# A change to a kernel

A Trainium2 kernel in raw Bass. Each change is traced through the code before it is run; then its result is given, and at the end why.

## The inputs

From the reference program:

~~~python
kernel_name = 'mk_flamingo_gated_d1_seqx_r4_e96f7a'
~~~

The reference program's inputs, by name, type and shape:

~~~text
x: float32 [16, 256, 256]
ctx_1024: float32 [16, 256, 256]
mask_BxSxS2_if1: int32 [16, 256, 256]
g_xattn: float32 [1]
g_ffn: float32 [1]
L0_xattn_Wq: float32 [256, 256]
L0_xattn_bq: float32 [256]
L0_xattn_Wk: float32 [256, 256]
L0_xattn_bk: float32 [256]
L0_xattn_Wv: float32 [256, 256]
L0_xattn_bv: float32 [256]
L0_xattn_Wo: float32 [256, 256]
L0_xattn_bo: float32 [256]
L0_ffn_rhs: float32 [256, 256]
~~~

## The kernel

This version passes the check below. Parts that the changes do not touch are left out, as marked.

~~~python
import numpy as np
import concourse.bass as bass
from concourse import mybir
from contextlib import ExitStack
F32 = mybir.dt.float32
F32R = mybir.dt.float32r
BF16 = mybir.dt.bfloat16
I32 = mybir.dt.int32
ACT = mybir.ActivationFunctionType
ALU = mybir.AluOpType
AXX = mybir.AxisListType.X
B, S, D, H = 16, 256, 256, 16
R = D // H
P = 128
T = S // P
DH = D // P
RING = 3
STACK = 4 * R
ZERO_TO = 96
# ... lines 20 to 26 stand in the diff
QMAX = 127.0
AMIN = 1e-12
MAGIC = 1.5 * 2.0 ** 23
NEG = -(2.0 ** 60)
SCALE = 1.0 / float(np.sqrt(R))
def build(nc, x, ctx, mask, g_x, g_f, wq, bq, wk, bk, wv, bv, wo, bo, rhs, out, den_scratch):
    with ExitStack() as stack:
# ... lines 34 to 39 left out
        ident = sb("ident", [P, P])
        neg_ident = sb("neg_ident", [P, T, T, P], BF16)
        ones = sb("ones", [P, P])
        neg_magic = sb("neg_magic", [P, 1])
        neg_half = sb("neg_half", [P, T])
# ... lines 45 to 48 left out
        q_bias = sb("q_bias", [P, 2])
        k_bias = sb("k_bias", [P, 2])
# ... lines 51 to 55 left out
        gates = sb("gates", [P, 2])
        gate_row = sb("gate_row", [1, 2])
        x_in = sb("x_in", [P, T, D])
        ctx_in = sb("ctx_in", [P, T, D])
        mask_in = sb("mask_in", [P, T, S], I32)
        stats = sb("stats", [P, T, 6])
        moments = sb("moments", [P, T, 2])
        var_eps = sb("var_eps", [P, T])
        neg_mean = sb("neg_mean", [P, T])
        rstd = sb("rstd", [P, T])
        shift = sb("shift", [P, T])
        xn = sb("xn", [P, T, D])
        xt = sb("xt", [P, DH, S])
        ct = sb("ct", [P, DH, S])
        q_hi = sb("q_hi", [P, 2, S], F32R)
        q_lo = sb("q_lo", [P, 2, S], F32R)
        k_hi = sb("k_hi", [P, 2, S], F32R)
        k_lo = sb("k_lo", [P, 2, S], F32R)
        qs = [sb(f"q_stack{i}", [P, H, S], F32R) for i in range(RING)]
        ks = [sb(f"k_stack{i}", [P, H, S], F32R) for i in range(RING)]
        va = [sb(f"v_ones{i}", [P, T, H, R + 1]) for i in range(RING)]
        zeros = [sb(f"mask_zero{i}", [P, T, S], BF16) for i in range(RING)]
        any_zero = sb("any_zero", [P, RING])
        flag = sb("flag", [1, 1])
        flag_each = sb("flag_each", [1, RING])
        neg_max = [sb(f"neg_max{i}", [P, T, H]) for i in range(RING)]
        max_row = sb("max_row", [H, S], F32R)
        probs = sb("probs", [P, PROBS, T, S])
        attn_strips = [sb(f"attn_strips{i}", [P, H // G, S]) for i in range(RING)]
        x_res = sb("x_res", [P, T, D])
# ... lines 86 to 89 left out
        x2 = sb("x2", [P, T, D])
# ... lines 91 to 100 left out
        y_q = sb("y_q", [P, DH, S], BF16)
# ... lines 102 to 104 left out
        pv = pb("pv", [P, 2, S])
        work_a = pb("work_a", [P, 2, S])
        work_c = pb("work_c", [P, 2, S])
# ... lines 108 to 111 left out
        WQ, WK, WV, WO, WR, WOP, RT = range(7)
        names = """weights_loaded rows_loaded stacks_filled const_ready pool_prep pe_prep act_prep dve_prep
# ... lines 114 to 118 left out
            s2_done probs_ready pv_done strips_ready
            den_inverted attn_ready o_projected x2_ready stats2_done moments2_done ln2_ready
            rstd2_done shift2_done y_ready amax_done scale_done inv_done rounded
            y_transposed yq_ready ffn_done ffn_scaled res_ready flag_counted""".split()
        sm = {n: sem(n) for n in names}
        q_stacked = [sem(f"q_stacked{i}") for i in range(RING)]
        k_stacked = [sem(f"k_stacked{i}") for i in range(RING)]
# ... lines 126 to 129 left out
        def count(b, per, plus=0):
            k, c = b
            return k * (RING * per) + (c * per + plus)
        def bank(b, h):
            return (b[1] * H + h) % S1_BANKS
        def late(b, n):
            return (b[0], b[1] + n)
        def ring(b):
            return b[1] % RING
        def turn(b, per):
            return b[0] * per + (b[1] // RING + 1) * per
        def index(b):
            return b[0] * RING + b[1]
        def first(b):
            return isinstance(b[0], int) and b[0] * RING + b[1] == 0
        def below(b, n):
            return isinstance(b[0], int) and b[0] * RING + b[1] < n
        def is_static(b):
            return isinstance(b[0], int)
        def run(engine, step):
            for i in range(-3, 3):
                step((0, i))
            rounds = (B - 6) // RING
            with engine.Fori(0, rounds) as k:
                for i in range(3, 3 + RING):
                    step((k, i))
            for i in range(3 + RING * rounds, B + 2):
                step((0, i))
        def plain(engine):
            engine.wait_ge(sm["weights_loaded"], 80)
        def held(engine, value):
            return value if isinstance(value, int) else engine.snap(value)
        def live(b):
            return not is_static(b) or 0 <= index(b) < B
        block = stack.enter_context(nc.Block())
        @block.sync
        def _(sp):
            for n, w in ((WQ, wq), (WK, wk), (WV, wv), (WO, wo), (WR, rhs)):
                sp.dma_start(w_in[:, n], w.rearrange("(t p) d -> p t d", p=P)).then_inc(sm["weights_loaded"], 16)
            for n, w in enumerate((bq, bk, bv, bo)):
                sp.dma_start(rows[n], w.rearrange("(a n) -> a n", a=1)).then_inc(sm["rows_loaded"], 16)
            for n, w in enumerate((g_x, g_f)):
                sp.dma_start(gate_row[0:1, n:n + 1], w.rearrange("(a n) -> a n", a=1)).then_inc(sm["rows_loaded"], 16)
            def dram(a, b):
                return a[bass.ds(index(b), 1)].rearrange("a (t p) d -> p (a t) d", p=P)
            def load_x(b):
                plain(sp)
                if not first(b):
                    sp.wait_ge(sm["xn_ready"], count(b, 2))
                sp.dma_start(x_in[:], dram(x, b)).then_inc(sm["x_loaded"], 16)
            def load_x_again(b):
                plain(sp)
                if not first(b):
                    sp.wait_ge(sm["x2_ready"], count(b, 1))
                sp.dma_start(x_res[:], dram(x, b)).then_inc(sm["x_again"], 16)
            def load_ctx(b):
                plain(sp)
                if not first(b):
                    sp.wait_ge(sm["ctx_transposed"], count(b, 1))
                sp.dma_start(ctx_in[:], dram(ctx, b)).then_inc(sm["ctx_loaded"], 16)
            def load_mask(b):
                plain(sp)
                if not first(b):
                    sp.wait_ge(sm["mask_flagged"], count(b, 1))
                sp.dma_start(mask_in[:], dram(mask, b)).then_inc(sm["mask_loaded"], 16)
            def stack_parts(dst, order, hi, lo, done):
                for n, part in enumerate(order):
# ... lines 197 to 202 stand in the diff
                    sp.dma_start(den[:], attn_strips[ring(c)][R:P:32, :, :]).then_inc(sm["den_loaded"], 16)
                    for j in range(G):
# ... lines 205 to 216 stand in the diff
                    sp.dma_start(den_scratch[:, :, :].rearrange("j g s -> (j g s)").rearrange("(p q) -> p q", q=64),
                                 den_inv[:]).then_inc(sm["den_stored"], 16)
                    sp.wait_ge(sm["den_stored"], count(c, 16, 16))
                    for j in range(G):
# ... lines 221 to 236 stand in the diff
                    sp.dma_start(dram(out, f), res[:]).then_inc(sm["out_stored"], 16)
            sp.wait_ge(sm["dve_prep"], 2)
            for i in range(RING):
                for part in (ks[i], qs[i]):
                    sp.dma_start(part[STACK:ZERO_TO].bitcast(F32),
                                 res[0:ZERO_TO - STACK, 0:1].to_broadcast([ZERO_TO - STACK, H, S])).then_inc(sm["stacks_filled"], 16)
                sp.dma_start(ks[i][SHIFT_ROW:KROWS].bitcast(F32),
                             res[0:1, 1:2].to_broadcast([1, H, S])).then_inc(sm["stacks_filled"], 16)
            load_x((0, 0))
            load_ctx((0, 0))
            load_mask((0, 0))
            run(sp, step)
            sp.wait_ge(sm["out_stored"], 16 * B)
        @block.gpsimd
        def _(pool):
            pool.memset(ones[:], 1.0).then_inc(sm["pool_prep"], 1)
            pool.memset(ident[:], 0.0).then_inc(sm["pool_prep"], 1)
            pool.memset(neg_half[:], -0.5).then_inc(sm["pool_prep"], 1)
            pool.memset(neg_magic[:], -MAGIC).then_inc(sm["pool_prep"], 1)
            pool.memset(any_zero[:], 0.0).then_inc(sm["pool_prep"], 1)
            pool.memset(neg_ident[:], 0.0).then_inc(sm["pool_prep"], 1)
            pool.wait_ge(sm["pool_prep"], 6)
            pool.affine_select(out=ident[:], in_=ident[:], compare_op=ALU.not_equal, fill=1.0, base=0,
                               pattern=[[-1, P]], channel_multiplier=1).then_inc(sm["pool_prep"], 1)
            pool.wait_ge(sm["pool_prep"], 7)
            for t in range(T):
                pool.tensor_scalar(neg_ident[:, t, t], ident[:], NEG, 0.0, ALU.mult, ALU.add).then_inc(sm["const_ready"], 1)
            for i in range(RING):
# ... lines 265 to 270 stand in the diff
                    pool.wait_ge(sm["ln2_ready"], count(f, 2, 2))
                    pool.tensor_tensor(rstd2[:], var_eps2[:], neg_half[:], ALU.pow).then_inc(sm["rstd2_done"], 1)
                    one = held(pool, count(f, 1, 1))
                    pool.wait_ge(sm["rstd2_done"], one)
                    pool.tensor_tensor(shift2[:], neg_mean2[:], rstd2[:], ALU.mult).then_inc(sm["shift2_done"], 1)
                    plain(pool)
                    pool.wait_ge(sm["shift2_done"], one)
# ... lines 278 to 296 stand in the diff
                    pool.tensor_tensor(attn_t[:], attn_t[:], den_all[:], ALU.mult).then_inc(sm["attn_ready"], 1)
                if live(c):
                    pool.wait_ge(sm["x_again"], count(c, 16, 16))
                    if first(c):
                        pool.wait_ge(sm["dve_prep"], DVE_PREP_ALL)
                    for t in range(T):
                        ins = pool.tensor_tensor(x_res[:, t], x_res[:, t], out_bias[:], ALU.add)
                    ins.then_inc(sm["xb_ready"], 1)
                if live(f):
                    pool.wait_ge(sm["ffn_scaled"], count(f, 2, 2))
                    pool.tensor_tensor(res[:], res[:], x2[:], ALU.add).then_inc(sm["res_ready"], 1)
            run(pool, step)
        @block.scalar
        def _(act):
            def evacuate_heads(dst, src):
                for d in range(DH):
                    for hf in range(2):
                        act.activation(dst[:, d, hf].rearrange("p (r h) -> p r h", h=H // 2),
                                       src[:, d].rearrange("p (h f r) -> p f r h", f=2, r=R)[:, hf],
                                       ACT.Copy).then_inc(sm["act_prep"], 1)
# ... lines 317 to 319 left out
            act.activation(wv_t[:], s1[0][:], ACT.Copy).then_inc(sm["act_prep"], 1)
            act.activation(wo_t[:], s1[1][:], ACT.Copy).then_inc(sm["act_prep"], 1)
            act.activation(q_bias[:], work_c[:, 0, 0:2], ACT.Copy).then_inc(sm["act_prep"], 1)
            act.activation(k_bias[:], work_c[:, 0, 2:4], ACT.Copy).then_inc(sm["act_prep"], 1)
            act.activation(v_bias[:], work_c[:, 0, 4:6], ACT.Copy).then_inc(sm["act_prep"], 1)
            act.activation(gates[:], work_c[:, 0, 6:8], ACT.Tanh).then_inc(sm["act_prep"], 1)
            act.wait_ge(sm["pe_prep"], 2)
            act.wait_ge(sm["pool_prep"], 6)
            act.activation(rhs_q[:], work_a[:], ACT.Identity, bias=neg_magic[:, 0:1]).then_inc(sm["act_prep"], 1)
            def step(i):
                e, a, m, b, c, f = late(i, 3), late(i, 2), late(i, 1), i, late(i, -1), late(i, -2)
                def exp_head(h):
                    act.wait_ge(sm["s2_done"], count(b, H, h + 1))
                    if h % G == 0 and (h >= PROBS or not first(b)):
                        act.wait_ge(sm["pv_done"], count(b, 4, (h - PROBS) // G + 1))
                    act.activation(probs[:, h % PROBS], s2[h % 2][:], ACT.Exp, scale=SCALE).then_inc(sm["probs_ready"], 1)
                def strips(b, g):
                    act.wait_ge(sm["pv_done"], count(b, 4, g + 1))
                    if g == 0 and not below(b, RING):
# ... lines 339 to 374 stand in the diff
                        act.wait_ge(sm["ctx_transposed"], count(e, 1, 1))
                        if not first(e):
                            act.wait_ge(sm["v_projected"], count(e, 1))
                        act.activation(ct[:], work_a[:], ACT.Copy).then_inc(sm["ct_ready"], 1)
                    if n == 12 and live(e):
                        act.wait_ge(sm["x_transposed"], count(e, 1, 1))
# ... lines 381 to 396 stand in the diff
        @block.vector
        def _(dve):
            dve.memset(res[:, 0], 0.0).then_inc(sm["dve_prep"], 1)
            dve.memset(res[:, 1], 1.0).then_inc(sm["dve_prep"], 1)
            dve.memset(pv[:], 0.0).then_inc(sm["dve_prep"], 1)
            dve.wait_ge(sm["weights_loaded"], 80)
            dve.wait_ge(sm["rows_loaded"], 96)
# ... lines 404 to 418 left out
            dve.tensor_scalar(rhs_amax[:, 1], rhs_amax[:, 0], AMIN, 1.0 / QMAX, ALU.max, ALU.mult).then_inc(sm["dve_prep"], 1)
# ... lines 420 to 422 left out
            for t in range(2):
                dve.tensor_scalar(w_in[:, RT, t], s1[2][:, t], rhs_amax[:, 2, t:t + 1], MAGIC,
                                  ALU.mult, ALU.add).then_inc(sm["dve_prep"], 1)
            dve.wait_ge(sm["pool_prep"], 7)
            dve.wait_ge(sm["act_prep"], ACT_PREP_GATES)
            for t in range(2):
                dve.tensor_scalar(w_in[:, WQ, t, 0:P], ident[:], rhs_amax[:, 1, t:t + 1], None,
                                  ALU.mult).then_inc(sm["dve_prep"], 1)
                dve.tensor_scalar(w_in[:, WK, t, 0:P], ones[:], v_bias[:, t:t + 1], None,
                                  ALU.mult).then_inc(sm["dve_prep"], 1)
            dve.wait_ge(sm["pe_prep"], 3)
            dve.tensor_scalar(rhs_scale[:], work_c[:, 0], gates[:, 1:2], None, ALU.mult).then_inc(sm["dve_prep"], 1)
            dve.tensor_scalar(out_bias[:], work_c[:, 1], gates[:, 0:1], None, ALU.mult).then_inc(sm["dve_prep"], 1)
            def step(i):
                e, a, m, b, c, f = late(i, 3), late(i, 2), late(i, 1), i, late(i, -1), late(i, -2)
                def reduce_scores(b, h):
# ... lines 439 to 446 stand in the diff
                for n in range(H):
                    if n + LEAD < H and live(m):
# ... lines 449 to 462 stand in the diff
                        if not first(f):
# ... lines 464 to 470 stand in the diff
                        if not first(a):
# ... lines 472 to 510 stand in the diff
                        else:
                            dve.wait_ge(sm["stacks_filled"], 16 * 3 * RING)
# ... lines 513 to 528 stand in the diff
            pe.wait_ge(sm["const_ready"], T + RING)
            pe.wait_ge(sm["dve_prep"], DVE_PREP_PERM)
            for n, dst in ((WQ, s2[0]), (WK, s2[1]), (WV, s1[0]), (WOP, s1[1]), (WR, s1[2])):
                for t in range(2):
                    for d in range(2):
                        pe.transpose(dst[:, d, t * P:(t + 1) * P], w_in[:, n, t, d * P:(d + 1) * P], ident[:])
            for hf in range(2):
                for col, n in ((0, 0), (2, 1)):
                    pe.matmul(work_c[:, 0, col + hf:col + hf + 1],
                              ordered[n][:, hf * P:(hf + 1) * P], ones[0:1, 0:1], start=True, stop=True)
                pe.matmul(work_c[:, 0, 4 + hf:5 + hf], ordered[2][:, hf * P:(hf + 1) * P], ones[0:1, 0:1],
                          start=True, stop=True)
            pe.matmul(work_c[:, 0, 6:8], ones[0:1, :], gate_row[0:1, :], start=True, stop=True).then_inc(sm["pe_prep"], 1)
            pe.wait_ge(sm["dve_prep"], DVE_PREP_PERM + 5)
            for t in range(2):
                for d in range(2):
                    last = pe.transpose(work_a[:, d, t * P:(t + 1) * P], w_in[:, RT, t, d * P:(d + 1) * P], ident[:])
            last.then_inc(sm["pe_prep"], 1)
            pe.wait_ge(sm["dve_prep"], DVE_PREP_PERM + 9)
            pe.wait_ge(sm["act_prep"], ACT_PREP_GATES)
            for t in range(2):
                pe.matmul(work_c[:, 0, t * P:(t + 1) * P], ones[:], w_in[:, WQ, t, 0:P], start=True, stop=True)
            for t in range(2):
                pe.matmul(work_c[:, 1], w_in[:, WK, t, 0:P], wo_t[:, t], start=(t == 0), stop=False)
            pe.matmul(work_c[:, 1], ones[0:1, :], rows[3], start=False, stop=True).then_inc(sm["pe_prep"], 1)
            pe.wait_ge(sm["dve_prep"], DVE_PREP_ALL)
            pe.wait_ge(sm["act_prep"], ACT_PREP_ALL)
            pe.wait_ge(sm["stacks_filled"], 16 * 3 * RING)
            def step(i):
                e, a, m, b, c, f = late(i, 3), late(i, 2), late(i, 1), i, late(i, -1), late(i, -2)
                def scores_by_key(h, masked):
                    if h == 0:
                        pe.wait_ge(sm["shift_stacked"], count(b, 16, 16))
                    if h >= 2 or not first(b):
                        pe.wait_ge(sm["probs_ready"], count(b, H, h - 1))
                    q, k, z = qs[ring(b)], ks[ring(b)], zeros[ring(b)]
                    for kt in range(T):
                        last = pe.matmul(s2[h % 2][:, kt], k[0:KROWS, h, kt * P:(kt + 1) * P],
                                         q[0:KROWS, h, :], start=True, stop=not masked)
                        if masked:
                            for qt in range(T):
                                last = pe.matmul(s2[h % 2][:, kt], z[:, qt, kt * P:(kt + 1) * P],
                                                 neg_ident[:, qt], start=False, stop=(qt == T - 1))
                    last.then_inc(sm["s2_done"], 1)
                def scores_by_query(b, h, masked):
                    q, k, z = qs[ring(b)], ks[ring(b)], zeros[ring(b)]
                    if h == 0:
                        pe.wait_ge(k_stacked[ring(b)], turn(b, 64))
                        pe.wait_ge(q_stacked[ring(b)], turn(b, 64))
                    if h >= S1_BANKS or not first(b):
                        pe.wait_ge(sm["s1_reduced"], count(b, H, h + 1 - S1_BANKS))
                    for qt in range(T):
                        last = pe.matmul(s1[bank(b, h)][:, qt], q[0:ZERO_TO, h, qt * P:(qt + 1) * P],
                                         k[0:ZERO_TO, h, :], start=True, stop=not masked)
                        if masked:
                            last = pe.matmul(s1[bank(b, h)][:, qt], neg_ident[:, 0, 0], z[:, qt],
                                             start=False, stop=True)
                    last.then_inc(sm["s1_done"], 1)
                def values(b, g):
                    pe.wait_ge(sm["probs_ready"], count(b, H, G * g + G))
                    if g == 0:
                        pe.wait_ge(sm["v_ready"], count(b, 1, 1))
                    if g > 0 or not first(b):
                        pe.wait_ge(sm["strips_ready"], count(b, 4, g))
                    for kt in range(T):
                        for j in range(G):
                            last = pe.matmul(pv[32 * j:32 * j + R + 1, 0], va[ring(b)][:, kt, G * g + j],
                                             probs[:, (G * g + j) % PROBS, kt], start=(kt == 0), stop=(kt == T - 1))
                    last.then_inc(sm["pv_done"], 1)
                def transpose(dst, src, done):
                    for t in range(T):
                        for d in range(DH):
                            last = pe.transpose(dst[:, d, t * P:(t + 1) * P], src[:, t, d * P:(d + 1) * P], ident[:])
                    last.then_inc(done, 1)
                def project(dst, n, left, right):
                    for d in range(DH):
                        last = pe.matmul(dst[:, n], left(d), right(d), start=(d == 0), stop=(d == DH - 1))
                    return last
                def project_q(n):
                    if n == 0:
                        pe.wait_ge(sm["k_lo_ready"], count(a, 2, 2))
# ... lines 610 to 619 stand in the diff
                        pe.wait_ge(sm["q_lo_ready"], count(a, 2, 2))
                    return project(work_a, n, lambda d: ct[:, d, n * P:(n + 1) * P], lambda d: wv_t[:, d])
                def project_out(n):
                    if n == 0:
# ... lines 624 to 650 stand in the diff
                    for t in range(T):
                        for d in range(DH):
                            last = pe.matmul(work_c[:, t], y_q[:, d, t * P:(t + 1) * P], rhs_q[:, d],
                                             start=(d == 0), stop=(d == DH - 1))
                    last.then_inc(sm["ffn_done"], 1)
                def slots(n0, n1, masked):
                    for n in range(n0, n1):
                        if live(b):
                            scores_by_key(n, masked)
                        if n + LEAD < H and live(m):
# ... lines 661 to 689 stand in the diff
                            ffn()
                        if n == 10 and live(e):
# ... lines 692 to 712 stand in the diff
                        with pe.If(has_zero != 0):
                            slots(n0, n1, True)
                        with pe.Else():
                            slots(n0, n1, False)
# ... lines 717 to 722 stand in the diff
    import concourse.bacc as bacc
    from concourse.bass_utils import run_bass_kernel_spmd
    nc = bacc.Bacc("TRN2", target_bir_lowering=False, num_devices=1)
    order = ["x", "ctx_1024", "mask_BxSxS2_if1", "g_xattn", "g_ffn", "L0_xattn_Wq", "L0_xattn_bq", "L0_xattn_Wk",
             "L0_xattn_bk", "L0_xattn_Wv", "L0_xattn_bv", "L0_xattn_Wo", "L0_xattn_bo", "L0_ffn_rhs"]
    arrays, args = {}, []
# ... lines 729 to 733 left out
    den_scratch = nc.dram_tensor("den_scratch", (G, H // G, S), F32, kind="Internal").ap()
# ... lines 735 to 737 left out
~~~

## The check

Each version is built for the chip and then run in the instruction-level simulator with its race detector on. The run must end, and the outputs must be finite and agree with the reference within bounds. A version can fail by a data race, a semaphore race, a deadlock, NaN or inf, wrong values, a read of memory that it has not written, or a refusal by the build. The simulator fills memory that was never written with NaN and refuses most reads of bytes that still belong to an earlier tile.

## Change 1, to the kernel above

~~~diff
--- before.py
+++ after.py
@@ -20,7 +20,7 @@
 SHIFT_ROW = ZERO_TO
 KROWS = SHIFT_ROW + 1
 G = 4
-LEAD = 4
+LEAD = 3
 PROBS = 8
 S1_BANKS = 3
 EPS = 1e-5
@@ -197,6 +197,12 @@
                     sp.dma_start(dst[n * R:(n + 1) * R, :, :].bitcast(F32), (lo if part else hi)[:].bitcast(F32)).then_inc(done, 16)
             def step(i):
                 e, a, c, f = late(i, 3), late(i, 2), late(i, -1), late(i, -2)
+                if live(a):
+                    plain(sp)
+                    if not below(a, RING):
+                        sp.wait_ge(sm["s2_done"], count(late(a, -RING), H, H))
+                    sp.wait_ge(sm["k_lo_ready"], count(a, 2, 2))
+                    stack_parts(ks[ring(a)], (0, 1, 0, 1), k_hi, k_lo, k_stacked[ring(a)])
                 if live(c):
                     plain(sp)
                     sp.wait_ge(sm["strips_ready"], count(c, 4, 4))
@@ -205,12 +211,14 @@
                         at = 64 * (j % 2)
                         sp.dma_start(attn_t[at:at + 64, j // 2, :],
                                      attn_strips[ring(c)][32 * j:32 * j + R, :, :]).then_inc(sm["attn_loaded"], 16)
+                if live(c):
+                    load_x_again(c)
+                if live(late(e, 1)):
+                    load_x(late(e, 1))
                 if live(a):
                     plain(sp)
-                    sp.wait_ge(sm["k_lo_ready"], count(a, 2, 2))
-                    stack_parts(ks[ring(a)], (0, 1, 0, 1), k_hi, k_lo, k_stacked[ring(a)])
-                if live(c):
-                    load_x_again(c)
+                    sp.wait_ge(sm["q_lo_ready"], count(a, 2, 2))
+                    stack_parts(qs[ring(a)], (0, 0, 1, 1), q_hi, q_lo, q_stacked[ring(a)])
                 if live(c):
                     plain(sp)
                     sp.wait_ge(sm["den_inverted"], count(c, 1, 1))
@@ -221,16 +229,10 @@
                         at = 64 * (j % 2)
                         sp.dma_start(den_all[at:at + 64, j // 2, :],
                                      den_scratch[j].partition_broadcast(R)).then_inc(sm["den_spread"], 16)
-                if live(a):
-                    plain(sp)
-                    sp.wait_ge(sm["q_lo_ready"], count(a, 2, 2))
-                    stack_parts(qs[ring(a)], (0, 0, 1, 1), q_hi, q_lo, q_stacked[ring(a)])
                 if live(a) and live(late(a, 1)):
                     load_mask(late(a, 1))
                 if live(late(e, 1)):
                     load_ctx(late(e, 1))
-                if live(late(e, 1)):
-                    load_x(late(e, 1))
                 if live(f):
                     plain(sp)
                     sp.wait_ge(sm["res_ready"], count(f, 1, 1))
@@ -265,6 +267,19 @@
                 pool.memset(va[i][:, :, :, R:R + 1], 1.0).then_inc(sm["const_ready"], 1)
             def step(i):
                 e, c, f = late(i, 3), late(i, -1), late(i, -2)
+                if live(e):
+                    if not first(e):
+                        pool.wait_ge(sm["x_transposed"], count(e, 1))
+                    pool.wait_ge(sm["ln_ready"], count(e, 2, 2))
+                    pool.tensor_tensor(rstd[:], var_eps[:], neg_half[:], ALU.pow).then_inc(sm["rstd_done"], 1)
+                    one = held(pool, count(e, 1, 1))
+                    pool.wait_ge(sm["rstd_done"], one)
+                    pool.tensor_tensor(shift[:], neg_mean[:], rstd[:], ALU.mult).then_inc(sm["shift_done"], 1)
+                    plain(pool)
+                    pool.wait_ge(sm["shift_done"], one)
+                    for t in range(T):
+                        pool.tensor_scalar(xn[:, t], x_in[:, t], rstd[:, t:t + 1], shift[:, t:t + 1],
+                                           ALU.mult, ALU.add).then_inc(sm["xn_ready"], 1)
                 if live(f):
                     if not first(f):
                         pool.wait_ge(sm["y_transposed"], count(f, 1))
@@ -278,19 +293,6 @@
                     for t in range(T):
                         pool.tensor_scalar(y[:, t], x2[:, t], rstd2[:, t:t + 1], shift2[:, t:t + 1],
                                            ALU.mult, ALU.add).then_inc(sm["y_ready"], 1)
-                if live(e):
-                    if not first(e):
-                        pool.wait_ge(sm["x_transposed"], count(e, 1))
-                    pool.wait_ge(sm["ln_ready"], count(e, 2, 2))
-                    pool.tensor_tensor(rstd[:], var_eps[:], neg_half[:], ALU.pow).then_inc(sm["rstd_done"], 1)
-                    one = held(pool, count(e, 1, 1))
-                    pool.wait_ge(sm["rstd_done"], one)
-                    pool.tensor_tensor(shift[:], neg_mean[:], rstd[:], ALU.mult).then_inc(sm["shift_done"], 1)
-                    plain(pool)
-                    pool.wait_ge(sm["shift_done"], one)
-                    for t in range(T):
-                        pool.tensor_scalar(xn[:, t], x_in[:, t], rstd[:, t:t + 1], shift[:, t:t + 1],
-                                           ALU.mult, ALU.add).then_inc(sm["xn_ready"], 1)
                 if live(c):
                     pool.wait_ge(sm["attn_loaded"], count(c, 64, 64))
                     pool.wait_ge(sm["den_spread"], count(c, 64, 64))
@@ -339,36 +341,34 @@
                         act.wait_ge(sm["attn_loaded"], count(late(b, -RING), 64, 64))
                         act.wait_ge(sm["den_loaded"], count(late(b, -RING), 16, 16))
                     act.activation(attn_strips[ring(b)][:, g], pv[:, 0], ACT.Copy).then_inc(sm["strips_ready"], 1)
-                def round_heads(dst, bias, projected, ready, stacked):
-                    act.wait_ge(projected, count(a, 1, 1))
-                    if not first(a):
-                        act.wait_ge(stacked[ring(late(a, -1))], turn(late(a, -1), 64))
+                def round_heads(b, dst, bias, projected, ready, stacked):
+                    act.wait_ge(projected, count(b, 1, 1))
+                    if not first(b):
+                        act.wait_ge(stacked[ring(late(b, -1))], turn(late(b, -1), 64))
                     for hf in range(2):
                         act.activation(dst[:, hf], work_a[:, hf], ACT.Identity, bias=bias[:, hf:hf + 1]).then_inc(ready, 1)
                 for n in range(H):
-                    if n == 1 and live(a):
-                        round_heads(k_hi, k_bias, sm["k_projected"], sm["k_hi_ready"], k_stacked)
                     if n == 2 and live(c):
                         strips(c, 3)
-                    if n == 5 and live(a):
-                        round_heads(q_hi, q_bias, sm["q_projected"], sm["q_hi_ready"], q_stacked)
+                    if n == 4 and live(a):
+                        round_heads(a, q_hi, q_bias, sm["q_projected"], sm["q_hi_ready"], q_stacked)
                     if n == 6 and live(a):
                         act.wait_ge(sm["flag_counted"], count(a, 1, 1))
-                        act.activation(flag_each[:], work_c[0:1, 1, 0:RING], ACT.Copy,
+                        act.activation(flag_each[:], pv[0:1, 1, 0:RING], ACT.Copy,
                                        accum_out=flag[:]).then_inc(sm["flag_ready"], 1)
                     if n == 6 and live(b):
                         strips(b, 0)
-                    if n == 7 and live(f):
-                        act.wait_ge(sm["y_transposed"], count(f, 1, 1))
-                        if not first(f):
-                            act.wait_ge(sm["ffn_done"], count(f, 1))
-                        act.activation(y_q[:], work_c[:], ACT.Identity, bias=neg_magic[:, 0:1]).then_inc(sm["yq_ready"], 1)
-                    if n == 9 and live(a):
+                    if n == 8 and live(a):
                         act.wait_ge(sm["v_projected"], count(a, 1, 1))
                         if not below(a, RING):
                             act.wait_ge(sm["pv_done"], count(late(a, -RING), 4, 4))
                         act.activation(va[ring(a)][:, :, :, 0:R], work_a[:].rearrange("p t (h r) -> p t h r", r=R),
                                        ACT.Copy).then_inc(sm["v_ready"], 1)
+                    if n == 9 and live(f):
+                        act.wait_ge(sm["y_transposed"], count(f, 1, 1))
+                        if not first(f):
+                            act.wait_ge(sm["ffn_done"], count(f, 1))
+                        act.activation(y_q[:], work_c[:], ACT.Identity, bias=neg_magic[:, 0:1]).then_inc(sm["yq_ready"], 1)
                     if n == 10 and live(b):
                         strips(b, 1)
                     if n == 11 and live(e):
@@ -381,16 +381,18 @@
                         if not first(e):
                             act.wait_ge(sm["q_projected"], count(e, 1))
                         act.activation(xt[:], work_a[:], ACT.Copy).then_inc(sm["xt_ready"], 1)
-                    if n == 14 and live(m):
+                    if n == 13 and live(b):
+                        strips(b, 2)
+                    if n == 15 and live(e):
+                        round_heads(e, k_hi, k_bias, sm["k_projected"], sm["k_hi_ready"], k_stacked)
+                    if n == 15 and live(m):
                         act.wait_ge(sm["max_transposed"], count(m, 1, 1))
                         if not first(m):
                             act.wait_ge(sm["shift_stacked"], count(m, 16))
-                        act.activation(max_row[:], work_a[0:H, 0, :], ACT.Copy).then_inc(sm["max_row_ready"], 1)
+                        act.activation(max_row[:], pv[0:H, 1, :], ACT.Copy).then_inc(sm["max_row_ready"], 1)
                         act.wait_ge(sm["max_row_ready"], count(m, 1, 1))
                         act.dma_start(qs[ring(m)][SHIFT_ROW:KROWS, :, :].bitcast(F32),
                                       max_row[:].bitcast(F32)).then_inc(sm["shift_stacked"], 16)
-                    if n == 14 and live(b):
-                        strips(b, 2)
                     if live(b):
                         exp_head(n)
             run(act, step)
@@ -439,8 +441,8 @@
                     dve.wait_ge(sm["s1_done"], count(b, H, h + 1))
                     dve.tensor_reduce(neg_max[ring(b)][:, :, h:h + 1], s1[bank(b, h)][:], AXX, ALU.max,
                                       negate=True).then_inc(sm["s1_reduced"], 1)
-                def low_part(dst, hi, bias, hi_ready, ready):
-                    dve.wait_ge(hi_ready, count(a, 2, 2))
+                def low_part(b, dst, hi, bias, hi_ready, ready):
+                    dve.wait_ge(hi_ready, count(b, 2, 2))
                     for hf in range(2):
                         dve.scalar_tensor_tensor(dst[:, hf], work_a[:, hf], bias[:, hf:hf + 1],
                                                  hi[:, hf].bitcast(F32), ALU.add, ALU.subtract).then_inc(ready, 1)
@@ -449,14 +451,35 @@
                         reduce_scores(m, n + LEAD)
                     if n + LEAD >= H and live(a):
                         reduce_scores(a, n + LEAD - H)
-                    if n == 0 and live(f):
+                    if n == 0 and live(e):
+                        dve.wait_ge(sm["x_loaded"], count(e, 16, 16))
+                        if not first(e):
+                            dve.wait_ge(sm["shift_done"], count(e, 1))
+                        for t in range(T):
+                            dve.bn_stats(stats[:, t], x_in[:, t]).then_inc(sm["stats_done"], 1)
+                        dve.wait_ge(sm["stats_done"], count(e, 2, 2))
+                    if n == 1 and live(e):
+                        for t in range(T):
+                            dve.bn_aggr(moments[:, t], stats[:, t]).then_inc(sm["moments_done"], 1)
+                        dve.wait_ge(sm["moments_done"], count(e, 2, 2))
+                        dve.tensor_scalar(var_eps[:], moments[:, :, 1], EPS, None, ALU.add).then_inc(sm["ln_ready"], 1)
+                        dve.tensor_scalar(neg_mean[:], moments[:, :, 0], -1.0, None, ALU.mult).then_inc(sm["ln_ready"], 1)
+                    if n == 1 and live(f):
+                        dve.wait_ge(sm["o_projected"], count(f, 1, 1))
+                        if not first(f):
+                            dve.wait_ge(sm["res_ready"], count(f, 1))
+                            dve.wait_ge(sm["y_ready"], count(f, 2))
+                        dve.wait_ge(sm["xb_ready"], count(f, 1, 1))
+                        dve.scalar_tensor_tensor(x2[:].rearrange("p t d -> p (t d)"),
+                                                 work_c[:].rearrange("p t d -> p (t d)"), gates[:, 0:1],
+                                                 x_res[:].rearrange("p t d -> p (t d)"),
+                                                 ALU.mult, ALU.add).then_inc(sm["x2_ready"], 1)
+                    if n == 2 and live(f):
                         dve.wait_ge(sm["x2_ready"], count(f, 1, 1))
                         for t in range(T):
                             dve.bn_stats(stats2[:, t], x2[:, t]).then_inc(sm["stats2_done"], 1)
                         dve.wait_ge(sm["stats2_done"], count(f, 2, 2))
-                    if n == 1 and live(a):
-                        low_part(k_lo, k_hi, k_bias, sm["k_hi_ready"], sm["k_lo_ready"])
-                    if n == 1 and live(f):
+                    if n == 3 and live(f):
                         for t in range(T):
                             dve.bn_aggr(moments2[:, t], stats2[:, t]).then_inc(sm["moments2_done"], 1)
                         dve.wait_ge(sm["moments2_done"], count(f, 2, 2))
@@ -464,7 +487,7 @@
                             dve.wait_ge(sm["shift2_done"], count(f, 1))
                         dve.tensor_scalar(var_eps2[:], moments2[:, :, 1], EPS, None, ALU.add).then_inc(sm["ln2_ready"], 1)
                         dve.tensor_scalar(neg_mean2[:], moments2[:, :, 0], -1.0, None, ALU.mult).then_inc(sm["ln2_ready"], 1)
-                    if n == 2 and live(a):
+                    if n == 4 and live(a):
                         dve.wait_ge(sm["mask_loaded"], count(a, 16, 16))
                         if not below(a, RING):
                             dve.wait_ge(sm["s2_done"], count(late(a, -RING), H, H))
@@ -472,39 +495,26 @@
                             dve.wait_ge(sm["flag_counted"], count(a, 1))
                         dve.tensor_scalar(zeros[ring(a)][:], mask_in[:], 0.0, 0.0, ALU.is_equal, ALU.max,
                                           accum_out=any_zero[:, ring(a):ring(a) + 1]).then_inc(sm["mask_flagged"], 1)
-                    if n == 3 and live(f):
+                    if n == 5 and live(a):
+                        low_part(a, q_lo, q_hi, q_bias, sm["q_hi_ready"], sm["q_lo_ready"])
+                    if n == 6 and live(f):
                         dve.wait_ge(sm["y_ready"], count(f, 2, 2))
                         dve.tensor_reduce(amax[:], y[:], AXX, ALU.max, apply_absolute_value=True).then_inc(sm["amax_done"], 1)
                         dve.wait_ge(sm["amax_done"], count(f, 1, 1))
                         dve.tensor_scalar(row_scale[:], amax[:], AMIN, 1.0 / QMAX, ALU.max, ALU.mult).then_inc(sm["scale_done"], 1)
                         dve.wait_ge(sm["scale_done"], count(f, 1, 1))
                         dve.reciprocal(row_inv[:], row_scale[:]).then_inc(sm["inv_done"], 1)
-                    if n == 4 and live(f):
+                    if n == 7 and live(f):
                         dve.wait_ge(sm["inv_done"], count(f, 1, 1))
                         for t in range(T):
                             dve.tensor_scalar(y[:, t], y[:, t], row_inv[:, t:t + 1], MAGIC,
                                               ALU.mult, ALU.add).then_inc(sm["rounded"], 1)
-                    if n == 4 and live(c):
+                    if n == 7 and live(c):
                         dve.wait_ge(sm["den_loaded"], count(c, 16, 16))
                         if not first(c):
                             dve.wait_ge(sm["den_stored"], count(c, 16))
                         dve.reciprocal(den_inv[:], den[:]).then_inc(sm["den_inverted"], 1)
-                    if n == 5 and live(a):
-                        low_part(q_lo, q_hi, q_bias, sm["q_hi_ready"], sm["q_lo_ready"])
-                    if n == 7 and live(e):
-                        dve.wait_ge(sm["x_loaded"], count(e, 16, 16))
-                        if not first(e):
-                            dve.wait_ge(sm["shift_done"], count(e, 1))
-                        for t in range(T):
-                            dve.bn_stats(stats[:, t], x_in[:, t]).then_inc(sm["stats_done"], 1)
-                        dve.wait_ge(sm["stats_done"], count(e, 2, 2))
-                    if n == 8 and live(e):
-                        for t in range(T):
-                            dve.bn_aggr(moments[:, t], stats[:, t]).then_inc(sm["moments_done"], 1)
-                        dve.wait_ge(sm["moments_done"], count(e, 2, 2))
-                        dve.tensor_scalar(var_eps[:], moments[:, :, 1], EPS, None, ALU.add).then_inc(sm["ln_ready"], 1)
-                        dve.tensor_scalar(neg_mean[:], moments[:, :, 0], -1.0, None, ALU.mult).then_inc(sm["ln_ready"], 1)
-                    if n == 10 and live(f):
+                    if n == 11 and live(f):
                         dve.wait_ge(sm["ffn_done"], count(f, 1, 1))
                         if not first(f):
                             dve.wait_ge(sm["out_stored"], count(f, 16))
@@ -513,16 +523,8 @@
                         for t in range(T):
                             dve.scalar_tensor_tensor(res[:, t], work_c[:, t], row_scale[:, t:t + 1], rhs_scale[:],
                                                      ALU.mult, ALU.mult).then_inc(sm["ffn_scaled"], 1)
-                    if n == 15 and live(c):
-                        dve.wait_ge(sm["o_projected"], count(c, 1, 1))
-                        if not first(c):
-                            dve.wait_ge(sm["res_ready"], count(c, 1))
-                            dve.wait_ge(sm["y_ready"], count(c, 2))
-                        dve.wait_ge(sm["xb_ready"], count(c, 1, 1))
-                        dve.scalar_tensor_tensor(x2[:].rearrange("p t d -> p (t d)"),
-                                                 work_c[:].rearrange("p t d -> p (t d)"), gates[:, 0:1],
-                                                 x_res[:].rearrange("p t d -> p (t d)"),
-                                                 ALU.mult, ALU.add).then_inc(sm["x2_ready"], 1)
+                    if n == 15 and live(e):
+                        low_part(e, k_lo, k_hi, k_bias, sm["k_hi_ready"], sm["k_lo_ready"])
             run(dve, step)
         @block.tensor
         def _(pe):
@@ -610,10 +612,7 @@
                     return project(work_a, n, lambda d: wq_t[:, d, n], lambda d: xt[:, d])
                 def project_k(n):
                     if n == 0:
-                        if live(m):
-                            pe.wait_ge(sm["max_row_ready"], count(m, 1, 1))
-                        else:
-                            pe.wait_ge(sm["xt_ready"], count(e, 1, 1))
+                        pe.wait_ge(sm["xt_ready"], count(e, 1, 1))
                     return project(work_a, n, lambda d: wk_t[:, d, n], lambda d: ct[:, d])
                 def project_v(n):
                     if n == 0:
@@ -624,27 +623,23 @@
                         pe.wait_ge(sm["attn_ready"], count(c, 1, 1))
                         if live(f):
                             pe.wait_ge(sm["ffn_scaled"], count(f, 2, 2))
-                        else:
-                            pe.wait_ge(sm["flag_ready"], count(a, 1, 1))
                     return project(work_c, n, lambda d: attn_t[:, d, n * P:(n + 1) * P], lambda d: wo_t[:, d])
                 def count_zeros():
-                    if live(f):
-                        pe.wait_ge(sm["x2_ready"], count(f, 1, 1))
-                    elif not first(a):
+                    if live(b):
+                        pe.wait_ge(sm["max_row_ready"], count(b, 1, 1))
+                    if not first(a):
                         pe.wait_ge(sm["flag_ready"], count(a, 1))
                     pe.wait_ge(sm["mask_flagged"], count(a, 1, 1))
-                    pe.matmul(work_c[0:1, 1, 0:RING], ones[:, 0:1], any_zero[:], start=True, stop=True)\
+                    pe.matmul(pv[0:1, 1, 0:RING], ones[:, 0:1], any_zero[:], start=True, stop=True)\
                         .then_inc(sm["flag_counted"], 1)
                 def transpose_max():
                     pe.wait_ge(sm["s1_reduced"], count(m, H, H))
-                    if live(e):
-                        pe.wait_ge(sm["xt_ready"], count(e, 1, 1))
-                    elif live(a):
-                        pe.wait_ge(sm["v_ready"], count(a, 1, 1))
+                    if live(a):
+                        pe.wait_ge(sm["flag_ready"], count(a, 1, 1))
                     else:
                         pe.wait_ge(sm["max_row_ready"], count(m, 1))
                     for t in range(T):
-                        last = pe.transpose(work_a[0:H, 0, t * P:(t + 1) * P], neg_max[ring(m)][:, t], ident[:])
+                        last = pe.transpose(pv[0:H, 1, t * P:(t + 1) * P], neg_max[ring(m)][:, t], ident[:])
                     last.then_inc(sm["max_transposed"], 1)
                 def ffn():
                     pe.wait_ge(sm["yq_ready"], count(f, 1, 1))
@@ -661,29 +656,26 @@
                             scores_by_query(m, n + LEAD, masked)
                         if n + LEAD >= H and live(a):
                             scores_by_query(a, n + LEAD - H, masked)
-                        if n == 0 and live(a):
-                            project_k(1).then_inc(sm["k_projected"], 1)
+                        if n == 0 and live(f):
+                            project_out(1).then_inc(sm["o_projected"], 1)
                         if n == 1 and live(c):
                             values(c, 3)
+                        if n == 2 and live(a):
+                            project_q(0)
                         if n == 3 and live(a):
-                            project_q(0)
-                        if n == 4 and live(a):
                             project_q(1).then_inc(sm["q_projected"], 1)
                         if n == 5 and live(a):
                             count_zeros()
                         if n == 5 and live(b):
                             values(b, 0)
-                        if n == 6 and live(f):
+                        if n == 6 and live(a):
+                            project_v(0)
+                        if n == 7 and live(a):
+                            project_v(1).then_inc(sm["v_projected"], 1)
+                        if n == 8 and live(f):
                             pe.wait_ge(sm["rounded"], count(f, 2, 2))
-                            if live(a):
-                                pe.wait_ge(sm["flag_ready"], count(a, 1, 1))
-                            else:
-                                pe.wait_ge(sm["x2_ready"], count(f, 1, 1))
+                            pe.wait_ge(sm["x2_ready"], count(f, 1, 1))
                             transpose(work_c, y, sm["y_transposed"])
-                        if n == 7 and live(a):
-                            project_v(0)
-                        if n == 8 and live(a):
-                            project_v(1).then_inc(sm["v_projected"], 1)
                         if n == 9 and live(b):
                             values(b, 1)
                         if n == 10 and live(f):
@@ -692,21 +684,22 @@
                             pe.wait_ge(sm["ctx_loaded"], count(e, 16, 16))
                             if live(a):
                                 pe.wait_ge(sm["v_ready"], count(a, 1, 1))
+                                pe.wait_ge(sm["flag_ready"], count(a, 1, 1))
                             transpose(work_a, ctx_in, sm["ctx_transposed"])
                         if n == 11 and live(e):
                             pe.wait_ge(sm["xn_ready"], count(e, 2, 2))
                             pe.wait_ge(sm["ct_ready"], count(e, 1, 1))
                             transpose(work_a, xn, sm["x_transposed"])
-                        if n == 12 and live(c):
+                        if n == 12 and live(b):
+                            values(b, 2)
+                        if n == 13 and live(e):
+                            project_k(0)
+                        if n == 14 and live(e):
+                            project_k(1).then_inc(sm["k_projected"], 1)
+                        if n == 14 and live(m):
+                            transpose_max()
+                        if n == 15 and live(c):
                             project_out(0)
-                        if n == 13 and live(b):
-                            values(b, 2)
-                        if n == 13 and live(m):
-                            transpose_max()
-                        if n == 14 and live(c):
-                            project_out(1).then_inc(sm["o_projected"], 1)
-                        if n == 15 and live(e):
-                            project_k(0)
                 def part(n0, n1, flagged):
                     if flagged:
                         has_zero = pe.value_load(flag[0:1, 0:1].bitcast(I32))
@@ -717,6 +710,8 @@
                     else:
                         slots(n0, n1, False)
                 part(0, H - LEAD, live(b) or live(m))
+                if live(a) and not live(e):
+                    pe.wait_ge(sm["flag_ready"], count(a, 1, 1))
                 part(H - LEAD, H, live(a) or live(b))
             run(pe, step)
 def kernel(**inputs):
~~~

### Trace

1. The diff, in order.
 - `LEAD` 4 to 3: s1 banks, `part` split at 13.
 - SP: K stacking of `a` first, with a new `s2_done` wait; `load_x` and Q stacking move ahead of the `den_inverted` wait.
 - Pool: layernorm of `e` moves ahead of that of `f`.
 - ACT: K rounding moves to `e` at n=15; Q to 4, V to 8, y_q to 9, `strips(b, 2)` to 13; the flag and max reads move from `work_c`/`work_a` to `pv[.., 1, ..]`.
 - DVE: stats of `e` at 0 and 1, x2 at 1 for `f`, the others later, K low part at 15 for `e`.
 - PE: `project_out(1)` at n=0 of the next step, Q at 2 and 3, V at 6 and 7, K at 13 and 14; `count_zeros` and `transpose_max` write `pv[.., 1, ..]`; `flag_ready` waits are added at n=10 and between the parts.

2. `LEAD = 3`. PE issues `scores_by_query(m, n + 3)` and waits `s1_reduced` for `h + 1 - S1_BANKS`. At n=0, h=3 it needs head 0 reduced, which DVE did at n=13 of the previous step. The bank `(b[1] * 16 + h) % 3` continues from head 15 of one batch to head 0 of the next, and a round of 3 batches adds 48, a multiple of 3. At n=13, `scores_by_query(a, 0)` needs both stacks of `a`. This closes if SP delivers them.

3. Can SP block before stacking Q? Take i=3, so e=6, a=5, c=2, f=1. K stacking waits `s2_done` for batch 2, finished in step 2, and `k_lo_ready` for batch 5, written at DVE n=15 of step 2 when 5 was `e`. Then come `strips_ready(c, 4, 4)` (ACT n=2), `x2_ready` through batch 1 (DVE n=1), and `xn_ready` through batch 6, needing `ln_ready` (DVE n=1) and Pool's first block. `q_lo_ready` comes at DVE n=5. None needs PE n=13, so there is no cycle. `den_inverted` follows at DVE n=7, whose n=6 needs `y_ready` from Pool's second block; Pool's third block alone needs `den_spread`.

4. Are the stack slots free? Batch 5 uses slot 2, last used by batch 2; `late(a, -RING)` is batch 2, and its 16 `s2_done` counts include every key-score read. Its query scores were earlier matmuls, and the Trainium skill (TensorE page) says matmuls start and complete in program order. `k_hi` is overwritten for `e` only after `k_stacked` of `late(e, -1)`. This closes.

5. `work_a` per step: Q at 2 and 3 waits `k_lo_ready(a)`; V at 6 waits `q_lo_ready(a)`; the ctx transpose at 10 waits `v_ready(a)`; the x transpose waits `ct_ready(e)`; K at 13 waits `xt_ready(e)`. Each waits for the previous reader of the whole bank. `ct` is replaced after `v_projected` of the preceding batch and `xt` after `q_projected`. Closed.

6. `work_c`: `project_out(0)` for `c` waits `ffn_scaled(f)`; one slot later, in the next step, `project_out(1)` raises `o_projected`; DVE n=1 computes x2; the y transpose at n=8 waits `x2_ready(f)`; FFN waits `yq_ready`; DVE n=11 reads the result. The last step B+1 still has f=B-1 live, so the late half is issued. `xb_ready(f)` came from Pool in the preceding step. No cycle appears.

7. Flag lifetime: PE loads it at the head of `part(0, 13, ...)`. ACT replaces it at n=6 after `flag_counted`, which PE raises later than that load. The second load follows `flag_ready(a)`, at n=10 with `e` live or by the added wait otherwise. Closed.

8. `pv` bytes. Its shape `[P, 2, S]` is 2 x 256 x 4 = 2048 bytes per partition, one bank. `values` writes `pv[32 * j:..., 0]`; the count goes to `pv[0:1, 1, 0:RING]` and the maxima to `pv[0:H, 1, :]`. The columns are disjoint from those of `values`. The two new users are ordered with each other: `count_zeros` waits `max_row_ready(b)`, `transpose_max` waits `flag_ready(a)` or the earlier `max_row_ready`. Both accumulation groups finish within their calls, so clearing the written bits harms no partial sum. Values are not in doubt here.

9. Same bank, however: is ACT's flag read kept apart from PE's `values`? At i=0, b=0 and a=2. PE at n=5 runs `count_zeros()`, then at once `values(b, 0)`, whose j=0 matmuls write partitions 0..16, quadrant 0 of this bank. Its waits are `probs_ready` >= 4, `v_ready(b)`, and `strips_ready` only when not first. ACT's order is exp 3, Q rounding, exp 4, exp 5, then at n=6 `act.activation(flag_each[:], pv[0:1, 1, 0:RING], ...)` after `flag_counted`. The fourth `probs_ready` is exp 3, before the flag read. No `flag_ready(a)` wait stands before `values(b, 0)`; the next is at n=10. So a PE write and an ACT read in bank `pv`, quadrant 0, have no order.
 The same holds for i=3, where `strips_ready` covers only the previous batch's strips.

10. Can they overlap in time? PE has already passed `scores_by_key(5)`, which needs `probs_ready` >= 4, so `values(b, 0)` can start directly after the count matmul. ACT may then be at exp 4 or exp 5 and reach the flag read while the eight matmuls run, or read at once if it is already waiting. Nothing excludes either.
 The Trainium skill (PSUM page) says that two engines on one bank and 32-partition quadrant at the same time raise `PSUM_COLLISION`, also at disjoint columns, and that guarding must be per bank and quadrant, not per address.

11. A second place: ACT's `strips(b, 2)` at n=13 reads `pv[:, 0]` after `values(b, 2)`. PE's `transpose_max` at n=14 writes `pv[0:H, 1]`. `scores_by_key(14)` waits `probs_ready` >= 13, which is exp 12, issued before `strips(b, 2)`. `s1_reduced(m, 16)` comes from DVE n=12, `flag_ready(a)` from ACT n=6, `xt_ready` from n=12. None covers `strips_ready(b, 3)`, so this pair is unordered too.
 The max read at n=15 precedes exp 15 on ACT, and `values(c, 3)` in the next step waits for 16 probabilities, so that pair closes. `count_zeros` at n=5 against `strips(c, 3)` closes through exp 3.

12. Weighing. Deadlock, slot reuse and flag lifetime close. The fault met first is at step i=0: the flag read against `values(b, 0)` in bank `pv`, followed by `strips(b, 2)` against `transpose_max`. The bytes are disjoint, so values would come out right if only byte overlap were examined; the check, however, counts a PSUM bank conflict as a data race. The forecast is a data race on the `pv` bank, with some doubt about whether the detector works by bank.

Verdict before the run: it fails with a data race (chance of passing: 35 in 100).

### Result

The version failed with a data race.

~~~text
PsumBankConflict: PSUM bank conflict (core 0): Activation READ(pv) and the earlier PE WRITE(pv) both use PSUM bank 5, partitions 0-31, and nothing orders them: the earlier instruction is PE instruction #164 and engine Activation is only synchronized with PE instructions through #159.
Prior Instruction I-3441 :  PE Matmult out=[dt.float32@pv_set:[[512, 17], [1, 256]]] in=[dt.float32@probs_set+256:[[4096, 128], [1, 256]], dt.float32@v_ones0_set+272:[[544, 128], [1, 17]]] start_tensor_calc=False stop_tensor_calc=True tile_size=(128, 32) tile_position=(0, 0) 
Current Instruction I-997 : ACT Activation wait:S[flag_counted]>=3 out=[dt.float32@flag_each_set:[[3, 1], [1, 3]], dt.float32@flag_set:[[1, 1], [1, 1]]] in=[dt.float32@pv_set+256:[[512, 1], [1, 3]], 0, 1, 0] func=ActivationFunctionType.Copy  update:S[flag_ready]++1
~~~

## Trying a fix

Step 9 found this: PE instruction #164 is a j=0, kt=1 matmul of `values(b, 0)`, and `flag_counted` at 3 (a=2) orders the ACT flag read only after #159. `values` needs `flag_ready(a)`; step 11's `transpose_max` needs `strips_ready(b)` at 3.

~~~diff
--- before.py
+++ after.py
@@ -591,4 +591,6 @@
                     if g == 0:
                         pe.wait_ge(sm["v_ready"], count(b, 1, 1))
+                        if live(a):
+                            pe.wait_ge(sm["flag_ready"], count(a, 1, 1))
                     if g > 0 or not first(b):
                         pe.wait_ge(sm["strips_ready"], count(b, 4, g))
@@ -635,4 +637,6 @@
                 def transpose_max():
                     pe.wait_ge(sm["s1_reduced"], count(m, H, H))
+                    if live(b):
+                        pe.wait_ge(sm["strips_ready"], count(b, 4, 3))
                     if live(a):
                         pe.wait_ge(sm["flag_ready"], count(a, 1, 1))
~~~

Both ACT reads of `pv` now finish before the next PE write to its bank. The flag read needs exp 5, whose `s2_done` PE raised before `values(b, 0)`; `strips(b, 2)` needs only `values(b, 2)`, issued at n=12. Neither wait makes a cycle, and later increments of both semaphores stay ordered. The remaining risk is a fault in `work_a`, `work_c` or the unprinted lines that the first race hid, so passing is likelier than not. Chance of passing: 80 in 100.

The patched version passed the check.

The pass bears out the `flag_ready` wait as the cure of the reported pair; no run tested the `strips_ready` hunk alone, and the patched version was not run on a chip. Given up: `values(b, 0)` beside exp 4 and exp 5, and `transpose_max` beside `strips(b, 2)`. "needs only `values(b, 2)`" is false: ACT's queue also puts `strips(b, 2)` behind exp 12 and the `xt` copy, whose PE work precedes n=13.

## Why change 1 failed

The rule comes from the message and the Trainium skill's PSUM page: accesses by two engines to one bank and 32-partition quadrant need an order, even at disjoint columns.

Before the change the flag lay in `work_c` and the maxima in `work_a`, so within the steps `pv` was shared only by `values` and `strips`, ordered by `pv_done` and `strips_ready`.

A chip can be harmed whenever the two overlap in time: the PSUM page measured `PSUM_COLLISION` and wrong read data for such pairs.

The trace in hindsight. Step 9 decided it and holds: it named the flag read against `values(b, 0)` at i=0 and the missing `flag_ready` wait. The result settles step 12's doubt: the detector goes by bank and partitions.

Step 11's pair, the `strips(b, 2)` read against `transpose_max`, holds by the printed waits. The run of the failing version stopped earlier, so that pair was never reported; the patched version orders it all the same. Neither step rested on left-out lines. In step 1, "the others later" is false for DVE's Q low part, which stays at n=5; nothing in the verdict rests on it.

To carry over. When a small result is moved into spare columns of a PSUM bank that is already in use, check every access by one engine against every access by another, reads and writes alike, by bank and 32-partition quadrant. Include the matmul issued right after the one that the reader waits for.
